# Second-layer layernorm statistics split between VectorE and GpSimd, with alternating in-place result buffers and a reciprocal-root refinement

A Trainium2 kernel in raw Bass, reviewed for correctness before it was run.

## The reference

~~~python
import numpy as np
import jax
import jax.numpy as jnp
def _softmax(x, axis=-1):
    return jax.nn.softmax(x, axis=axis)
def _gelu(x):
    return jax.nn.gelu(x, approximate=True)
def _silu(x):
    return jax.nn.silu(x)
def _sigmoid(x):
    return jax.nn.sigmoid(x)
def _layernorm(x, axis=-1, eps=1e-05):
    m = jnp.mean(x, axis=axis, keepdims=True)
    v = jnp.var(x, axis=axis, keepdims=True)
    return (x - m) / jnp.sqrt(v + eps)
def _scatter_add(tgt, idx, src, axis=0):
    return tgt.at[idx].add(src)
def _segment_sum(src, seg, n):
    return jax.ops.segment_sum(src, seg, n)
kernel_name = 'mk_adj_resnorm_d2_adj_r2_8fed75'
def setup_inputs(seed: int=0):
    np.random.seed(seed)
    _w = jnp.asarray
    def _rec_inputs():
        import jax
        import jax.numpy as jnp
        _gk = jax.random.key(seed)
        x = -0.0005207 + 1.001 * jax.random.normal(jax.random.fold_in(_gk, 1), (8192, 128), jnp.float32)
        _a = jax.random.bernoulli(jax.random.fold_in(_gk, 2), 0.000976562, (8192, 8192))
        _a = jnp.logical_or(_a, jnp.eye(8192, dtype=bool))
        _af = _a.astype(jnp.float32)
        _af = _af * jax.random.uniform(jax.random.fold_in(_gk, 3), (8192, 8192), jnp.float32, 0.05, 1)
        adj = _af
        return (x, adj)
    x, adj = _rec_inputs()
    def _L0_gnn_setup():
        import jax, jax.numpy as jnp
        import numpy as np
        IN_DIM = 128
        OUT_DIM = 128
        N = 8192
        key = jax.random.key(seed)
        k_x, k_adj, k_w, k_b = jax.random.split(key, 4)
        x = jax.random.normal(k_x, (N, IN_DIM), dtype=jnp.float32)
        adj = jax.random.uniform(k_adj, (N, N), dtype=jnp.float32)
        bound = 1.0 / np.sqrt(2 * IN_DIM)
        W = jax.random.uniform(k_w, (OUT_DIM, 2 * IN_DIM), dtype=jnp.float32, minval=-bound, maxval=bound)
        b = jax.random.uniform(k_b, (OUT_DIM,), dtype=jnp.float32, minval=-bound, maxval=bound)
        return {'x': x, 'adj': adj, 'W': W, 'b': b}
    _L0_gnn_all = _L0_gnn_setup()
    _L0_gnn_in = {k: v for k, v in _L0_gnn_all.items() if k in ('W', 'b')}
    del _L0_gnn_all
    def _L1_gnn_setup():
        import jax, jax.numpy as jnp
        import numpy as np
        ALPHA = 0.1
        N, F = (8192, 128)
        key = jax.random.key(seed)
        k1, k2, k3 = jax.random.split(key, 3)
        x = jax.random.normal(k1, (N, F), dtype=jnp.float32)
        adj = jax.random.uniform(k2, (N, N), dtype=jnp.float32)
        h = jax.random.normal(k3, (N, F), dtype=jnp.float32)
        return {'x': x, 'adj': adj, 'h': h}
    _L1_gnn_all = _L1_gnn_setup()
    _L1_gnn_in = {k: v for k, v in _L1_gnn_all.items() if k in ('h',)}
    del _L1_gnn_all
    return {'x': x, 'adj': adj, 'L0_gnn_W': _L0_gnn_in['W'], 'L0_gnn_b': _L0_gnn_in['b'], 'L1_gnn_h': _L1_gnn_in['h']}
def reference(x, adj, L0_gnn_W, L0_gnn_b, L1_gnn_h):
    import jax
    import jax.numpy as jnp
    def _L0_gnn_ref(x, adj, W, b):
        import jax, jax.numpy as jnp
        import numpy as np
        IN_DIM = 128
        OUT_DIM = 128
        N = 8192
        h_N = jnp.matmul(adj, x)
        h_cat = jnp.concatenate([x, h_N], axis=-1)
        out = jnp.maximum(jnp.einsum('nd,od->no', h_cat, W) + b, 0.0)
        return out
    def _L1_gnn_ref(x, adj, h):
        import jax, jax.numpy as jnp
        import numpy as np
        ALPHA = 0.1
        N, F = (8192, 128)
        return (1.0 - ALPHA) * (adj @ x) + ALPHA * h
    x = _layernorm(x + _L0_gnn_ref(x, adj, L0_gnn_W, L0_gnn_b), axis=-1)
    x = _layernorm(x + _L1_gnn_ref(x, adj, L1_gnn_h), axis=-1)
    return x
_drawn_inputs = setup_inputs
def setup_inputs(seed=0):
    import zlib
    import numpy as np
    out = dict(_drawn_inputs(seed))
    spreads = {}
    factors = {}
    for name, (base, spread) in spreads.items():
        noise = np.random.default_rng([zlib.crc32(name.encode()), seed]).standard_normal(out[name].shape)
        drawn = base * np.exp(spread * noise) if base else spread * noise
        out[name] = jnp.asarray(drawn.astype(out[name].dtype))
    for name, factor in factors.items():
        out[name] = (out[name] * factor).astype(out[name].dtype)
    return out
~~~

## The kernel before

This version passed the check below.

~~~python
from contextlib import ExitStack
import concourse.bass as bass
from concourse import mybir
F32 = mybir.dt.float32
F32R = mybir.dt.float32r
ALU = mybir.AluOpType
ACT = mybir.ActivationFunctionType
P = 128
NODES = 8192
FEAT = 128
GROUP = 512
GROUPS = NODES // GROUP
SUPERS = 8
PER_SUPER = GROUPS // SUPERS
LAG = GROUPS // 2
LAG_SUPER = SUPERS // 2
BLOCKS = GROUP // P
TILES = GROUPS
UNIT = 2 * GROUP
RAW_SLOTS = 4
SPLIT_SLOTS = 4
CHUNKS = 4
EPS = 1e-5
ALPHA = 0.1
CHAIN = 10
def second_pass_tiles(sup):
    return list(range((sup + LAG_SUPER if sup < LAG_SUPER else sup) * PER_SUPER, TILES))
class Body:
    def __init__(self, layer, sup, n, prev):
        self.layer, self.sup, self.n, self.prev = layer, sup, n, prev
        first = sup * PER_SUPER
        self.shared, self.extra = [], []
        if layer == 0:
            self.g = n
            own = list(range(first, TILES))
            self.shared = list(range(first))
            if sup < LAG_SUPER:
                self.base = n * (2 * TILES)
                self.stores = n
            else:
                self.extra = list(range(first - LAG, first))
                self.base = n * (2 * TILES + 2 * LAG) + (-LAG * 2 * LAG)
                self.stores = n * 2 + -LAG
        else:
            self.g = n - GROUPS
            own = second_pass_tiles(sup)
            before = PASS1_UNITS + sum(PER_SUPER * 2 * len(second_pass_tiles(s)) for s in range(sup))
            self.base = n * (2 * len(own)) + (before - (GROUPS + first) * 2 * len(own))
        self.tiles = ([("own", j) for j in own[:-2]] + [("shared", j) for j in self.shared[:-2]]
                      + [("extra", j) for j in self.extra] + [("shared", j) for j in self.shared[-2:]]
                      + [("own", j) for j in own[-2:]])
        self.units = 2 * len(self.tiles)
        self.after_extra = self.units - 8
        self.after_shared = self.units - 4
        self.late = layer == 1 and sup > 0
        if layer == 1:
            self.first2 = (self.base - PASS1_UNITS) // 2
    def slot(self, t):
        return t % RAW_SLOTS if self.layer == 0 else RING[(self.first2 + t) % len(RING)]
    def loaded(self, t):
        if self.layer == 0:
            return self.base * (16 // (2 * RAW_SLOTS)) + 16 * (t // RAW_SLOTS + 2)
        rounds = (self.first2 + t) // len(RING) + 1
        if self.slot(t) >= RAW_SLOTS:
            return 16 * rounds
        return 16 * (1 + PASS1_UNITS // (2 * RAW_SLOTS) + rounds)
PASS1_UNITS = GROUPS * 2 * TILES + (GROUPS - LAG) * 2 * LAG
UNITS = PASS1_UNITS + sum(PER_SUPER * 2 * len(second_pass_tiles(s)) for s in range(SUPERS))
RING = [4, 5, 6, 7, 8, 9, 0, 1, 10, 2, 3, 11]
def turns(eng, run, last_apart=False):
    for n in range(PER_SUPER):
        run(Body(0, 0, n, 0 if n else None))
    for sup in range(1, SUPERS - 1 if last_apart else SUPERS):
        with eng.Fori(sup * PER_SUPER, (sup + 1) * PER_SUPER) as n:
            run(Body(0, sup, n, 0))
    if last_apart:
        for n in range(GROUPS - PER_SUPER, GROUPS):
            run(Body(0, SUPERS - 1, n, 0))
    for n in range(GROUPS, 2 * GROUPS):
        run(Body(1, (n - GROUPS) // PER_SUPER, n, 1 if n > GROUPS else 0))
def positive(value):
    return not isinstance(value, int) or value > 0
def resnorm_kernel(nc, xp, xt, at, w, bias, ht, out, partial):
    ctx = ExitStack()
    with ctx:
        def sb(name, shape, dt=F32):
            return ctx.enter_context(nc.sbuf_tensor(name, shape, dt))
        def sem(name):
            return ctx.enter_context(nc.semaphore(name))
        y1 = sb("y1", [P, NODES], F32R)
        y2 = sb("y2", [P, NODES], F32R)
        y1f, y2f = (t[:, :].bitcast(F32) for t in (y1, y2))
        raw = sb("raw", [P, RAW_SLOTS, 2 * UNIT])
        a1 = sb("a1", [P, SPLIT_SLOTS, UNIT], F32R)
        a2 = sb("a2", [P, SPLIT_SLOTS, UNIT], F32R)
        a1f = a1[:, :, :].bitcast(F32)
        wt = sb("wt", [P, 2, FEAT])
        biasb = sb("biasb", [P, FEAT])
        side = sb("side", [P, GROUP])
        ident = side[:, :P]
        hT = sb("hT", [P, GROUP])
        sumT = sb("sumT", [P, GROUP])
        part = sb("part", [P, GROUP])
        xs = sb("xs", [P, GROUP])
        res = sb("res", [P, GROUP])
        nrm = sb("nrm", [P, GROUP])
        stats = sb("stats", [P, BLOCKS, 6])
        small = sb("small", [P, 13, BLOCKS])
        (msum, mdif, m2, mean, within, between, var, root, inv, half, root2, rstd, shift) = (
            small[:, k, :] for k in range(13))
        with nc.sbuf_tensor("xparts", [P, GROUPS, 2, GROUP], F32R) as xparts:
            pass
        spare = sb("spare", [P, GROUPS // 2, 2 * UNIT])
        xf = xparts[:, :, :, :].bitcast(F32)
        xflat = xf.rearrange("p g h c -> p (g h c)")
        acc = ctx.enter_context(nc.psum_tensor("acc", [P, 2 * GROUP], F32))
        acc2 = ctx.enter_context(nc.psum_tensor("acc2", [P, GROUP], F32))
        acc1 = ctx.enter_context(nc.psum_tensor("acc1", [P, GROUP], F32))
        z = ctx.enter_context(nc.psum_tensor("z", [P, GROUP], F32))
        const_loaded = sem("const_loaded")
        ident_zero = sem("ident_zero")
        ident_ready = sem("ident_ready")
        slot_loaded = [sem(f"slot_loaded{k}") for k in range(len(RING))]
        x1_ready = sem("x1_ready")
        x2_ready = sem("x2_ready")
        a1_ready = sem("a1_ready")
        a2_ready = sem("a2_ready")
        units_used = sem("units_used")
        xt_loaded = sem("xt_loaded")
        h_loaded = sem("h_loaded")
        xs_ready = sem("xs_ready")
        sum0_ready = sem("sum0_ready")
        sum1_ready = sem("sum1_ready")
        z_ready = sem("z_ready")
        chain = sem("chain")
        biased = sem("biased")
        root_ready = sem("root_ready")
        norm_ready = sem("norm_ready")
        y1_ready = sem("y1_ready")
        y2_ready = sem("y2_ready")
        part_ready = sem("part_ready")
        part_stored = sem("part_stored")
        part_loaded = sem("part_loaded")
        mid_loaded = sem("mid_loaded")
        mid_added = sem("mid_added")
        mid_ready = sem("mid_ready")
        out_stored = sem("out_stored")
        block = ctx.enter_context(nc.Block())
        def half_of(slot, half_):
            cols = slice(half_ * UNIT, (half_ + 1) * UNIT)
            return raw[:, slot, cols] if slot < RAW_SLOTS else spare[:, slot - RAW_SLOTS, cols]
        def chunk(tile, c, part_):
            return tile[:, c * (GROUPS // CHUNKS):(c + 1) * (GROUPS // CHUNKS), part_, :]
        def blocks(tile):
            return tile[:, :].rearrange("p (b f) -> p b f", b=BLOCKS)
        @block.sync
        def _(sp):
            for c in range(CHUNKS):
                sp.dma_start(raw[:, c, :], xp[c]).then_inc(slot_loaded[c], 16)
            ahead = [(g - GROUPS, j) for g in range(GROUPS, 2 * GROUPS)
                     for _, j in Body(1, (g - GROUPS) // PER_SUPER, g, 1).tiles]
            def second_pass_load(i):
                slot = RING[i % len(RING)]
                if i >= len(RING):
                    sp.wait_ge(a2_ready, PASS1_UNITS + 2 * (i - len(RING)) + 2)
                elif slot < RAW_SLOTS:
                    sp.wait_ge(a2_ready, PASS1_UNITS - 2 * (RAW_SLOTS - slot) + 2)
                else:
                    done = last_turn.tiles.index(("own" if slot == RING[-1] else "shared", 2 * (slot - RAW_SLOTS) + 1))
                    sp.wait_ge(units_used, last_turn.base + 2 * done + 2)
                    if slot == RING[-1]:
                        sp.wait_ge(xs_ready, GROUPS)
                tile = at[ahead[i][0], ahead[i][1]]
                place = raw[:, slot, :] if slot < RAW_SLOTS else spare[:, slot - RAW_SLOTS, :]
                sp.dma_start(place, tile).then_inc(slot_loaded[slot], 16)
            last_turn = Body(0, SUPERS - 1, GROUPS - 1, 0)
            early = RING.index(0)
            def turn(b):
                if b.layer == 1:
                    for t in range(len(b.tiles)):
                        if b.first2 + t >= early:
                            second_pass_load(b.first2 + t)
                    return
                for t, (kind, j) in enumerate(b.tiles):
                    tile = at[b.n + -LAG, j] if kind == "extra" else at[b.g, j]
                    sp.lower_val(tile.offset * 4)
                    if isinstance(b.n, int) and b.n == 0 and t < RAW_SLOTS:
                        sp.wait_ge(x2_ready, t + 1)
                    else:
                        sp.wait_ge(a2_ready, b.base + (2 * t - 2 * RAW_SLOTS + 2))
                    sp.dma_start(raw[:, b.slot(t), :], tile).then_inc(slot_loaded[b.slot(t)], 16)
                    if isinstance(b.n, int) and b.n == GROUPS - 1 and t >= 7 and t % 2 == 1 and (t - 7) // 2 < early:
                        second_pass_load((t - 7) // 2)
            turns(sp, turn, last_apart=True)
        @block.scalar
        def _(act):
            for c in range(CHUNKS):
                act.wait_ge(slot_loaded[c], 16)
                act.activation(chunk(xparts, c, 0), raw[:, c, :].rearrange("p (g c) -> p g c", g=GROUPS // CHUNKS),
                               ACT.Copy).then_inc(x1_ready, 1)
            def sum0_out(n):
                act.activation(sumT[:, :], acc[:, bass.ds(n % 2 * GROUP, GROUP)], ACT.Copy).then_inc(sum0_ready, 1)
            def root_step(n):
                act.wait_ge(chain, n * CHAIN + 5)
                act.activation(root, var, ACT.Sqrt).then_inc(root_ready, 1)
            def norm_step(n, layer):
                act.wait_ge(chain, n * CHAIN + CHAIN)
                if layer == 0:
                    if positive(n):
                        act.wait_ge(y2_ready, n)
                else:
                    act.wait_ge(y2_ready, GROUPS)
                    if positive(n - GROUPS):
                        act.wait_ge(out_stored, (n - GROUPS) * 16)
                for k in range(BLOCKS):
                    last = act.activation(blocks(nrm)[:, k, :], blocks(res)[:, k, :], ACT.Identity,
                                          bias=shift[:, k:k + 1], scale=rstd[:, k:k + 1])
                last.then_inc(norm_ready, 1)
            def y1_step(n):
                act.wait_ge(norm_ready, n + 1)
                act.activation(y1[:, bass.ds(n * GROUP, GROUP)], nrm[:, :], ACT.Copy).then_inc(y1_ready, 1)
            def turn(b):
                prev = b.n + -1
                for u in range(b.units):
                    if u % 2 == 0:
                        act.wait_ge(slot_loaded[b.slot(u // 2)], b.loaded(u // 2))
                    if not (isinstance(b.n, int) and b.n == 0 and u < SPLIT_SLOTS):
                        act.wait_ge(units_used, b.base + (u - SPLIT_SLOTS + 1))
                    act.activation(a1[:, u % SPLIT_SLOTS, :], half_of(b.slot(u // 2), u % 2),
                                   ACT.Copy).then_inc(a1_ready, 1)
                    if u == 2 and b.prev == 0:
                        act.wait_ge(units_used, b.base)
                        if positive(prev):
                            act.wait_ge(z_ready, prev)
                        sum0_out(prev)
                    if b.shared and not b.extra and u == b.after_shared + 2:
                        act.wait_ge(units_used, b.base + b.after_shared)
                        act.wait_ge(part_stored, b.stores * 16)
                        act.activation(part[:, :], acc1[:, :], ACT.Copy).then_inc(part_ready, 1)
                    if b.prev == 0:
                        if u == min(13, b.units - 1):
                            root_step(prev)
                        if u == min(19, b.units - 1):
                            norm_step(prev, 0)
                        if u == min(20, b.units - 1):
                            y1_step(prev)
                    if b.late:
                        if u == 0:
                            root_step(b.n + -2)
                        if u == 3:
                            norm_step(b.n + -2, 1)
            turns(act, turn)
            for n in (2 * GROUPS - 2, 2 * GROUPS - 1):
                root_step(n)
                norm_step(n, 1)
        @block.vector
        def _(dve):
            for c in range(CHUNKS):
                dve.wait_ge(x1_ready, c + 1)
                dve.tensor_tensor(chunk(xparts, c, 1), raw[:, c, :].rearrange("p (g c) -> p g c", g=GROUPS // CHUNKS),
                                  chunk(xf, c, 0), ALU.subtract).then_inc(x2_ready, 1)
            def sum1_out(n):
                dve.wait_ge(part_loaded, (n - GROUPS) * 16 + 16)
                dve.tensor_tensor(sumT[:, :], acc[:, bass.ds(n % 2 * GROUP, GROUP)], part[:, :],
                                  ALU.add).then_inc(sum1_ready, 1)
            def steps(n, layer, late=False):
                def done(ins):
                    ins.then_inc(chain, 1)
                def wait(k):
                    dve.wait_ge(chain, n * CHAIN + k)
                def bias_step():
                    if positive(n):
                        dve.wait_ge(norm_ready, n)
                    dve.wait_ge(const_loaded, 32)
                    dve.wait_ge(z_ready, n + 1)
                    dve.tensor_tensor(blocks(res), blocks(z), biasb[:, :].unsqueeze(1).broadcast_to([P, BLOCKS, FEAT]),
                                      ALU.add).then_inc(biased, 1)
                def step1():
                    dve.wait_ge(xs_ready, n + 1)
                    if layer == 0:
                        dve.wait_ge(biased, n + 1)
                        done(dve.scalar_tensor_tensor(res[:, :], res[:, :], 0.0, xs[:, :], ALU.max, ALU.add))
                    else:
                        dve.wait_ge(norm_ready, n)
                        dve.wait_ge(z_ready, n + 1)
                        done(dve.scalar_tensor_tensor(res[:, :], z[:, :], 1.0 - ALPHA, xs[:, :], ALU.mult, ALU.add))
                def step2():
                    wait(1)
                    for k in range(BLOCKS):
                        last = dve.bn_stats(stats[:, k, :], blocks(res)[:, k, :])
                    done(last)
                def step3():
                    wait(2)
                    dve.tensor_tensor(msum, stats[:, :, 1], stats[:, :, 4], ALU.add)
                    dve.tensor_tensor(mdif, stats[:, :, 1], stats[:, :, 4], ALU.subtract)
                    done(dve.tensor_tensor(m2, stats[:, :, 2], stats[:, :, 5], ALU.add))
                def step4():
                    wait(3)
                    dve.tensor_scalar(mean, msum, 0.5, None, ALU.mult)
                    dve.tensor_scalar(within, m2, 1.0 / FEAT, EPS, ALU.mult, ALU.add)
                    done(dve.scalar_tensor_tensor(between, mdif, 0.25, mdif, ALU.mult, ALU.mult))
                def step5():
                    wait(4)
                    done(dve.tensor_tensor(var, within, between, ALU.add))
                def step6():
                    dve.wait_ge(root_ready, n + 1)
                    done(dve.reciprocal(inv, root))
                def step7():
                    wait(6)
                    done(dve.scalar_tensor_tensor(half, inv, 0.5, var, ALU.mult, ALU.mult))
                def step8():
                    wait(7)
                    done(dve.scalar_tensor_tensor(root2, root, 0.5, half, ALU.mult, ALU.add))
                def step9():
                    wait(8)
                    done(dve.reciprocal(rstd, root2))
                def step10():
                    wait(9)
                    done(dve.scalar_tensor_tensor(shift, mean, -1.0, rstd, ALU.mult, ALU.mult))
                def split_step():
                    dve.wait_ge(y1_ready, n + 1)
                    at_n = bass.ds(n * GROUP, GROUP)
                    dve.tensor_tensor(y2[:, at_n], nrm[:, :], y1f[:, at_n], ALU.subtract).then_inc(y2_ready, 1)
                if layer == 0:
                    listed = [(7, bias_step), (8, step1), (9, step2), (10, step3), (11, step4), (12, step5),
                              (14, step6), (15, step7), (16, step8), (17, step9), (18, step10), (21, split_step)]
                elif late:
                    listed = [(1, step6), (1, step7), (1, step8), (2, step9), (2, step10)]
                else:
                    listed = [(3, step1), (4, step2), (5, step3), (6, step4), (7, step5)]
                return listed
            def turn(b):
                prev = b.n + -1
                todo = steps(prev, b.prev) if b.prev is not None else []
                if b.late:
                    todo = steps(b.n + -2, 1, late=True) + todo
                for u in range(b.units):
                    dve.wait_ge(a1_ready, b.base + (u + 1))
                    dve.tensor_tensor(a2[:, u % SPLIT_SLOTS, :],
                                      half_of(b.slot(u // 2), u % 2),
                                      a1f[:, u % SPLIT_SLOTS, :], ALU.subtract).then_inc(a2_ready, 1)
                    if u == 1 and b.prev == 1:
                        dve.wait_ge(units_used, b.base)
                        dve.wait_ge(z_ready, prev)
                        sum1_out(prev)
                    if b.extra and u == b.after_extra + 1:
                        dve.wait_ge(units_used, b.base + b.after_extra)
                        dve.wait_ge(mid_loaded, (b.n - LAG) * 16 + 16)
                        dve.tensor_tensor(part[:, :], acc2[:, :], part[:, :], ALU.add).then_inc(mid_added, 1)
                    if b.extra and u == b.after_extra + 2:
                        dve.wait_ge(mid_added, b.n - (LAG - 1))
                        dve.wait_ge(h_loaded, b.n * 32 + (16 - LAG * 32))
                        dve.scalar_tensor_tensor(part[:, :], hT[:, :], ALPHA / (1.0 - ALPHA), part[:, :],
                                                 ALU.mult, ALU.add).then_inc(mid_ready, 1)
                    if b.extra and u == b.after_shared + 2:
                        dve.wait_ge(units_used, b.base + b.after_shared)
                        dve.wait_ge(h_loaded, b.n * 32 + (32 - LAG * 32))
                        dve.wait_ge(part_stored, b.stores * 16 + 16)
                        dve.scalar_tensor_tensor(part[:, :], hT[:, :], ALPHA / (1.0 - ALPHA), acc1[:, :],
                                                 ALU.mult, ALU.add).then_inc(part_ready, 1)
                    for when, step in todo:
                        if min(when, b.units - 1) == u:
                            step()
            turns(dve, turn)
            dve.wait_ge(units_used, UNITS)
            dve.wait_ge(z_ready, 2 * GROUPS - 1)
            sum1_out(2 * GROUPS - 1)
            for n, late in ((2 * GROUPS - 2, True), (2 * GROUPS - 1, False), (2 * GROUPS - 1, True)):
                for _, step in steps(n, 1, late):
                    step()
        @block.tensor
        def _(pe):
            def x_parts(step):
                cols = slice(step % BLOCKS * FEAT, (step % BLOCKS + 1) * FEAT)
                return xparts[:, step // BLOCKS, 0, cols], xparts[:, step // BLOCKS, 1, cols]
            def y_parts(step):
                cols = slice(step * FEAT, (step + 1) * FEAT)
                return y1[:, cols], y2[:, cols]
            def three(dst, parts, slot, half_, first, last):
                w1, w2 = parts
                cols = slice(half_ * GROUP, (half_ + 1) * GROUP)
                pe.matmul(dst, w1, a1[:, slot, cols], start=first, stop=False)
                pe.matmul(dst, w2, a1[:, slot, cols], start=False, stop=False)
                return pe.matmul(dst, w1, a2[:, slot, cols], start=False, stop=last)
            def epilogue(n, layer):
                if layer == 0:
                    pe.wait_ge(const_loaded, 32)
                    pe.wait_ge(xt_loaded, n * 16 + 16)
                    pe.wait_ge(sum0_ready, n + 1)
                    for k in range(BLOCKS):
                        rows = slice(k * P, (k + 1) * P)
                        pe.matmul(z[:, rows], side[:, rows], wt[:, 0, :], start=True, stop=False)
                        last = pe.matmul(z[:, rows], sumT[:, rows], wt[:, 1, :], start=False, stop=True)
                else:
                    pe.wait_ge(ident_ready, 1)
                    pe.wait_ge(sum1_ready, n - (GROUPS - 1))
                    for k in range(BLOCKS):
                        rows = slice(k * P, (k + 1) * P)
                        last = pe.transpose(z[:, rows], sumT[:, rows], ident)
                last.then_inc(z_ready, 1)
            def turn(b):
                own = acc[:, bass.ds(b.n % 2 * GROUP, GROUP)]
                for t, (kind, j) in enumerate(b.tiles):
                    if isinstance(b.n, int) and b.n == 0 and j % (TILES // CHUNKS) == 0:
                        pe.wait_ge(x2_ready, j // (TILES // CHUNKS) + 1)
                    if kind == "shared" and j == b.shared[0]:
                        pe.wait_ge(y2_ready, b.shared[-1])
                        pe.wait_ge(part_ready, b.n - 1)
                    if kind == "shared" and j == b.shared[-1]:
                        pe.wait_ge(y2_ready, len(b.shared))
                    if b.layer == 1 and isinstance(b.n, int):
                        if t == 0:
                            pe.wait_ge(y2_ready, GROUPS - 1)
                        if j == GROUPS - 1:
                            pe.wait_ge(y2_ready, GROUPS)
                    for half_ in range(2):
                        u = 2 * t + half_
                        slot = u % SPLIT_SLOTS
                        pe.wait_ge(a2_ready, b.base + (u + 1))
                        for s in range(2):
                            step = j * BLOCKS + 2 * half_ + s
                            sub = (half_, s)
                            if kind == "extra":
                                last = three(acc2[:, :], y_parts(step), slot, s,
                                             (j, sub) == (b.extra[0], (0, 0)), (j, sub) == (b.extra[-1], (1, 1)))
                                continue
                            last = three(own, x_parts(step) if b.layer == 0 else y_parts(step), slot, s,
                                         (t, sub) == (0, (0, 0)), (t, sub) == (len(b.tiles) - 1, (1, 1)))
                            if kind == "shared":
                                last = three(acc1[:, :], y_parts(step), slot, s,
                                             (j, sub) == (b.shared[0], (0, 0)), (j, sub) == (b.shared[-1], (1, 1)))
                        last.then_inc(units_used, 1)
                    if b.prev == 1 - t:
                        epilogue(b.n + -1, b.prev)
            turns(pe, turn)
            pe.wait_ge(chain, (2 * GROUPS - 2) * CHAIN + 1)
            epilogue(2 * GROUPS - 1, 1)
        @block.gpsimd
        def _(pool):
            pool.dma_start(wt[:, :, :], w).then_inc(const_loaded, 16)
            pool.dma_start(biasb[:, :], bias).then_inc(const_loaded, 16)
            pool.memset(part[:, :], 0.0).then_inc(part_ready, 1)
            pool.wait_ge(part_ready, 1)
            for g in range(PER_SUPER):
                pool.dma_start(partial[g], part[:, :]).then_inc(part_stored, 16)
            pool.wait_ge(x2_ready, CHUNKS)
            def turn(b):
                first = isinstance(b.n, int) and b.n == 0
                at_g = bass.ds(b.g * GROUP, GROUP)
                if b.layer == 0:
                    if not first:
                        pool.wait_ge(z_ready, b.n)
                    pool.dma_start(side[:, :], xt[:, at_g]).then_inc(xt_loaded, 16)
                    if b.extra:
                        pool.dma_start(hT[:, :], ht[:, bass.ds(b.n * GROUP + -LAG * GROUP, GROUP)]).then_inc(h_loaded, 16)
                        pool.wait_ge(part_stored, b.stores * 16)
                        pool.dma_start(part[:, :], partial[b.n + -LAG]).then_inc(mid_loaded, 16)
                        pool.wait_ge(mid_ready, b.n - (LAG - 1))
                    if not first:
                        pool.wait_ge(chain, b.n * CHAIN + (1 - CHAIN))
                    pool.tensor_tensor(xs[:, :], xflat[:, bass.ds(b.g * (2 * GROUP), GROUP)],
                                       xflat[:, bass.ds(b.g * (2 * GROUP) + GROUP, GROUP)], ALU.add).then_inc(xs_ready, 1)
                    if b.extra:
                        pool.dma_start(partial[b.n + -LAG], part[:, :]).then_inc(part_stored, 16)
                        pool.dma_start(hT[:, :], ht[:, at_g]).then_inc(h_loaded, 16)
                    if b.shared:
                        pool.wait_ge(part_ready, b.n)
                        pool.dma_start(partial[b.g], part[:, :]).then_inc(part_stored, 16)
                else:
                    if isinstance(b.n, int) and b.n == GROUPS:
                        pool.wait_ge(z_ready, GROUPS)
                        pool.memset(ident, 0.0).then_inc(ident_zero, 1)
                        pool.wait_ge(ident_zero, 1)
                        pool.affine_select(out=ident, in_=ident, compare_op=ALU.not_equal, fill=1.0,
                                           base=0, pattern=[[-1, P]], channel_multiplier=1).then_inc(ident_ready, 1)
                        pool.wait_ge(part_stored, (GROUPS + GROUPS - LAG) * 16)
                    else:
                        pool.wait_ge(sum1_ready, b.n - GROUPS)
                    pool.dma_start(part[:, :], partial[b.g]).then_inc(part_loaded, 16)
                    if b.late:
                        store(b.n + -2)
                    pool.wait_ge(chain, b.n * CHAIN + (1 - CHAIN))
                    if isinstance(b.n, int) and b.n == GROUPS:
                        pool.wait_ge(y2_ready, GROUPS)
                    pool.tensor_tensor(xs[:, :], y1f[:, at_g], y2f[:, at_g], ALU.add).then_inc(xs_ready, 1)
            def store(n):
                pool.wait_ge(norm_ready, n + 1)
                pool.dma_start(out[n - GROUPS], blocks(nrm)).then_inc(out_stored, 16)
            turns(pool, turn)
            store(2 * GROUPS - 2)
            store(2 * GROUPS - 1)
            pool.wait_ge(out_stored, GROUPS * 16)
def kernel(x, adj, L0_gnn_W, L0_gnn_b, L1_gnn_h):
    import numpy as np
    import concourse.bacc as bacc
    from concourse.bass_utils import run_bass_kernel_spmd
    x, adj, w, b, h = (np.asarray(a) for a in (x, adj, L0_gnn_W, L0_gnn_b, L1_gnn_h))
    c = np.ascontiguousarray
    arrays = {
        "xp": c(x.reshape(CHUNKS, -1, P, FEAT).transpose(0, 2, 1, 3)).reshape(CHUNKS, P, -1),
        "xt": c(x.T),
        "ht": c(h.T),
        "at": c(adj.reshape(GROUPS, GROUP, TILES, BLOCKS, P).transpose(0, 2, 4, 3, 1)).reshape(
            GROUPS, TILES, P, BLOCKS * GROUP),
        "w": c(w.reshape(FEAT, 2, FEAT).transpose(2, 1, 0)),
        "bias": c(np.broadcast_to(b, (P, FEAT))),
    }
    nc = bacc.Bacc("TRN2", target_bir_lowering=False, num_devices=1)
    ins = {k: nc.dram_tensor(k, a.shape, mybir.dt.from_np(a.dtype), kind="ExternalInput").ap()
           for k, a in arrays.items()}
    out = nc.dram_tensor("out", (NODES, FEAT), F32, kind="ExternalOutput").ap()
    partial = nc.dram_tensor("partial", (GROUPS, P, GROUP), F32).ap()
    resnorm_kernel(nc, ins["xp"], ins["xt"], ins["at"], ins["w"], ins["bias"], ins["ht"],
                   out.rearrange("(g b p) f -> g p b f", g=GROUPS, b=BLOCKS), partial)
    r = run_bass_kernel_spmd(nc, [arrays], core_ids=[0])
    return r.results[0]["out"]
~~~

## The change

The change takes small layernorm operations off VectorE in the second pass, where short turns leave it little slack. The mean and variance steps and the refinement of the reciprocal root run on GpSimd, while VectorE keeps the residual add, `bn_stats` and one reciprocal. Scalar-tensor-tensor forms become plain `tensor_tensor` and `tensor_scalar`, and the Newton step now refines 1/sqrt directly, so one chain has 12 links. Second-layer results alternate between `res` and `nrm`, are normalised in place, and are stored under one semaphore per parity, so a store can overlap the next group.

~~~diff
--- before.py
+++ after.py
@@ -21,9 +21,9 @@
 SPLIT_SLOTS = 4
 CHUNKS = 4
 EPS = 1e-5
 ALPHA = 0.1
-CHAIN = 10
+CHAIN = 12
 def second_pass_tiles(sup):
     return list(range((sup + LAG_SUPER if sup < LAG_SUPER else sup) * PER_SUPER, TILES))
 class Body:
     def __init__(self, layer, sup, n, prev):
@@ -104,11 +104,11 @@
         xs = sb("xs", [P, GROUP])
         res = sb("res", [P, GROUP])
         nrm = sb("nrm", [P, GROUP])
         stats = sb("stats", [P, BLOCKS, 6])
-        small = sb("small", [P, 13, BLOCKS])
-        (msum, mdif, m2, mean, within, between, var, root, inv, half, root2, rstd, shift) = (
-            small[:, k, :] for k in range(13))
+        small = sb("small", [P, 15, BLOCKS])
+        (msum, mdif, m2, nmean, within, half, between, var, root, inv, square, term, factor, rstd, shift) = (
+            small[:, k, :] for k in range(15))
         with nc.sbuf_tensor("xparts", [P, GROUPS, 2, GROUP], F32R) as xparts:
             pass
         spare = sb("spare", [P, GROUPS // 2, 2 * UNIT])
         xf = xparts[:, :, :, :].bitcast(F32)
@@ -143,13 +143,50 @@
         part_loaded = sem("part_loaded")
         mid_loaded = sem("mid_loaded")
         mid_added = sem("mid_added")
         mid_ready = sem("mid_ready")
-        out_stored = sem("out_stored")
+        out_stored = [sem("even_out_stored"), sem("odd_out_stored")]
         block = ctx.enter_context(nc.Block())
         def half_of(slot, half_):
             cols = slice(half_ * UNIT, (half_ + 1) * UNIT)
             return raw[:, slot, cols] if slot < RAW_SLOTS else spare[:, slot - RAW_SLOTS, cols]
+        def norm_buffer(n):
+            return (res, nrm)[n % 2]
+        def moment_steps(eng, n):
+            def step3():
+                eng.wait_ge(chain, n * CHAIN + 2)
+                eng.tensor_tensor(msum, stats[:, :, 1], stats[:, :, 4], ALU.add)
+                eng.tensor_tensor(mdif, stats[:, :, 1], stats[:, :, 4], ALU.subtract)
+                eng.tensor_tensor(m2, stats[:, :, 2], stats[:, :, 5], ALU.add).then_inc(chain, 1)
+            def step4():
+                eng.wait_ge(chain, n * CHAIN + 3)
+                eng.tensor_scalar(nmean, msum, -0.5, None, ALU.mult)
+                eng.tensor_scalar(within, m2, 1.0 / FEAT, EPS, ALU.mult, ALU.add)
+                eng.tensor_scalar(half, mdif, 0.5, None, ALU.mult).then_inc(chain, 1)
+            def step5():
+                eng.wait_ge(chain, n * CHAIN + 4)
+                eng.tensor_tensor(between, half, half, ALU.mult).then_inc(chain, 1)
+            def step6():
+                eng.wait_ge(chain, n * CHAIN + 5)
+                eng.tensor_tensor(var, within, between, ALU.add).then_inc(chain, 1)
+            return [step3, step4, step5, step6]
+        def root_steps(eng, n):
+            def step8():
+                eng.wait_ge(chain, n * CHAIN + 7)
+                eng.tensor_tensor(square, inv, inv, ALU.mult).then_inc(chain, 1)
+            def step9():
+                eng.wait_ge(chain, n * CHAIN + 8)
+                eng.tensor_tensor(term, square, var, ALU.mult).then_inc(chain, 1)
+            def step10():
+                eng.wait_ge(chain, n * CHAIN + 9)
+                eng.tensor_scalar(factor, term, -0.5, 1.5, ALU.mult, ALU.add).then_inc(chain, 1)
+            def step11():
+                eng.wait_ge(chain, n * CHAIN + 10)
+                eng.tensor_tensor(rstd, factor, inv, ALU.mult).then_inc(chain, 1)
+            def step12():
+                eng.wait_ge(chain, n * CHAIN + 11)
+                eng.tensor_tensor(shift, nmean, rstd, ALU.mult).then_inc(chain, 1)
+            return [step8, step9, step10, step11, step12]
         def chunk(tile, c, part_):
             return tile[:, c * (GROUPS // CHUNKS):(c + 1) * (GROUPS // CHUNKS), part_, :]
         def blocks(tile):
             return tile[:, :].rearrange("p (b f) -> p b f", b=BLOCKS)
@@ -200,21 +237,20 @@
                                ACT.Copy).then_inc(x1_ready, 1)
             def sum0_out(n):
                 act.activation(sumT[:, :], acc[:, bass.ds(n % 2 * GROUP, GROUP)], ACT.Copy).then_inc(sum0_ready, 1)
             def root_step(n):
-                act.wait_ge(chain, n * CHAIN + 5)
+                act.wait_ge(chain, n * CHAIN + 6)
                 act.activation(root, var, ACT.Sqrt).then_inc(root_ready, 1)
             def norm_step(n, layer):
                 act.wait_ge(chain, n * CHAIN + CHAIN)
                 if layer == 0:
                     if positive(n):
                         act.wait_ge(y2_ready, n)
+                    before, after = res, nrm
                 else:
-                    act.wait_ge(y2_ready, GROUPS)
-                    if positive(n - GROUPS):
-                        act.wait_ge(out_stored, (n - GROUPS) * 16)
+                    before = after = norm_buffer(n)
                 for k in range(BLOCKS):
-                    last = act.activation(blocks(nrm)[:, k, :], blocks(res)[:, k, :], ACT.Identity,
+                    last = act.activation(blocks(after)[:, k, :], blocks(before)[:, k, :], ACT.Identity,
                                           bias=shift[:, k:k + 1], scale=rstd[:, k:k + 1])
                 last.then_inc(norm_ready, 1)
             def y1_step(n):
                 act.wait_ge(norm_ready, n + 1)
@@ -265,10 +301,8 @@
                                   ALU.add).then_inc(sum1_ready, 1)
             def steps(n, layer, late=False):
                 def done(ins):
                     ins.then_inc(chain, 1)
-                def wait(k):
-                    dve.wait_ge(chain, n * CHAIN + k)
                 def bias_step():
                     if positive(n):
                         dve.wait_ge(norm_ready, n)
                     dve.wait_ge(const_loaded, 32)
@@ -280,56 +314,32 @@
                     if layer == 0:
                         dve.wait_ge(biased, n + 1)
                         done(dve.scalar_tensor_tensor(res[:, :], res[:, :], 0.0, xs[:, :], ALU.max, ALU.add))
                     else:
-                        dve.wait_ge(norm_ready, n)
+                        dve.wait_ge(chain, n * CHAIN)
+                        if n - GROUPS < 2:
+                            dve.wait_ge(y2_ready, GROUPS)
+                        else:
+                            dve.wait_ge(out_stored[n % 2], (n - GROUPS) // 2 * 16)
                         dve.wait_ge(z_ready, n + 1)
-                        done(dve.scalar_tensor_tensor(res[:, :], z[:, :], 1.0 - ALPHA, xs[:, :], ALU.mult, ALU.add))
+                        done(dve.scalar_tensor_tensor(norm_buffer(n)[:, :], z[:, :], 1.0 - ALPHA, xs[:, :], ALU.mult, ALU.add))
                 def step2():
-                    wait(1)
+                    dve.wait_ge(chain, n * CHAIN + 1)
+                    source = res if layer == 0 else norm_buffer(n)
                     for k in range(BLOCKS):
-                        last = dve.bn_stats(stats[:, k, :], blocks(res)[:, k, :])
+                        last = dve.bn_stats(stats[:, k, :], blocks(source)[:, k, :])
                     done(last)
-                def step3():
-                    wait(2)
-                    dve.tensor_tensor(msum, stats[:, :, 1], stats[:, :, 4], ALU.add)
-                    dve.tensor_tensor(mdif, stats[:, :, 1], stats[:, :, 4], ALU.subtract)
-                    done(dve.tensor_tensor(m2, stats[:, :, 2], stats[:, :, 5], ALU.add))
-                def step4():
-                    wait(3)
-                    dve.tensor_scalar(mean, msum, 0.5, None, ALU.mult)
-                    dve.tensor_scalar(within, m2, 1.0 / FEAT, EPS, ALU.mult, ALU.add)
-                    done(dve.scalar_tensor_tensor(between, mdif, 0.25, mdif, ALU.mult, ALU.mult))
-                def step5():
-                    wait(4)
-                    done(dve.tensor_tensor(var, within, between, ALU.add))
-                def step6():
-                    dve.wait_ge(root_ready, n + 1)
-                    done(dve.reciprocal(inv, root))
-                def step7():
-                    wait(6)
-                    done(dve.scalar_tensor_tensor(half, inv, 0.5, var, ALU.mult, ALU.mult))
-                def step8():
-                    wait(7)
-                    done(dve.scalar_tensor_tensor(root2, root, 0.5, half, ALU.mult, ALU.add))
-                def step9():
-                    wait(8)
-                    done(dve.reciprocal(rstd, root2))
-                def step10():
-                    wait(9)
-                    done(dve.scalar_tensor_tensor(shift, mean, -1.0, rstd, ALU.mult, ALU.mult))
                 def split_step():
                     dve.wait_ge(y1_ready, n + 1)
                     at_n = bass.ds(n * GROUP, GROUP)
                     dve.tensor_tensor(y2[:, at_n], nrm[:, :], y1f[:, at_n], ALU.subtract).then_inc(y2_ready, 1)
+                def step7():
+                    dve.wait_ge(root_ready, n + 1)
+                    done(dve.reciprocal(inv, root))
                 if layer == 0:
-                    listed = [(7, bias_step), (8, step1), (9, step2), (10, step3), (11, step4), (12, step5),
-                              (14, step6), (15, step7), (16, step8), (17, step9), (18, step10), (21, split_step)]
-                elif late:
-                    listed = [(1, step6), (1, step7), (1, step8), (2, step9), (2, step10)]
-                else:
-                    listed = [(3, step1), (4, step2), (5, step3), (6, step4), (7, step5)]
-                return listed
+                    return ([(7, bias_step), (8, step1), (9, step2)] + list(zip((10, 11, 12, 12), moment_steps(dve, n)))
+                            + [(14, step7)] + list(zip((15, 15, 16, 17, 18), root_steps(dve, n))) + [(21, split_step)])
+                return [(1, step7)] if late else [(3, step1), (4, step2)]
             def turn(b):
                 prev = b.n + -1
                 todo = steps(prev, b.prev) if b.prev is not None else []
                 if b.late:
@@ -338,8 +348,11 @@
                     dve.wait_ge(a1_ready, b.base + (u + 1))
                     dve.tensor_tensor(a2[:, u % SPLIT_SLOTS, :],
                                       half_of(b.slot(u // 2), u % 2),
                                       a1f[:, u % SPLIT_SLOTS, :], ALU.subtract).then_inc(a2_ready, 1)
+                    for when, step in todo:
+                        if min(when, b.units - 1) == u:
+                            step()
                     if u == 1 and b.prev == 1:
                         dve.wait_ge(units_used, b.base)
                         dve.wait_ge(z_ready, prev)
                         sum1_out(prev)
@@ -357,11 +370,8 @@
                         dve.wait_ge(h_loaded, b.n * 32 + (32 - LAG * 32))
                         dve.wait_ge(part_stored, b.stores * 16 + 16)
                         dve.scalar_tensor_tensor(part[:, :], hT[:, :], ALPHA / (1.0 - ALPHA), acc1[:, :],
                                                  ALU.mult, ALU.add).then_inc(part_ready, 1)
-                    for when, step in todo:
-                        if min(when, b.units - 1) == u:
-                            step()
             turns(dve, turn)
             dve.wait_ge(units_used, UNITS)
             dve.wait_ge(z_ready, 2 * GROUPS - 1)
             sum1_out(2 * GROUPS - 1)
@@ -466,8 +476,11 @@
                     if b.shared:
                         pool.wait_ge(part_ready, b.n)
                         pool.dma_start(partial[b.g], part[:, :]).then_inc(part_stored, 16)
                 else:
+                    if b.late:
+                        for step in root_steps(pool, b.n - 2):
+                            step()
                     if isinstance(b.n, int) and b.n == GROUPS:
                         pool.wait_ge(z_ready, GROUPS)
                         pool.memset(ident, 0.0).then_inc(ident_zero, 1)
                         pool.wait_ge(ident_zero, 1)
@@ -476,21 +489,29 @@
                         pool.wait_ge(part_stored, (GROUPS + GROUPS - LAG) * 16)
                     else:
                         pool.wait_ge(sum1_ready, b.n - GROUPS)
                     pool.dma_start(part[:, :], partial[b.g]).then_inc(part_loaded, 16)
-                    if b.late:
-                        store(b.n + -2)
+                    if b.prev == 1:
+                        for step in moment_steps(pool, b.n - 1):
+                            step()
                     pool.wait_ge(chain, b.n * CHAIN + (1 - CHAIN))
                     if isinstance(b.n, int) and b.n == GROUPS:
                         pool.wait_ge(y2_ready, GROUPS)
                     pool.tensor_tensor(xs[:, :], y1f[:, at_g], y2f[:, at_g], ALU.add).then_inc(xs_ready, 1)
+                    if b.late:
+                        store(b.n - 2)
             def store(n):
                 pool.wait_ge(norm_ready, n + 1)
-                pool.dma_start(out[n - GROUPS], blocks(nrm)).then_inc(out_stored, 16)
+                pool.dma_start(out[n - GROUPS], blocks(norm_buffer(n))).then_inc(out_stored[n % 2], 16)
             turns(pool, turn)
+            for step in root_steps(pool, 2 * GROUPS - 2):
+                step()
             store(2 * GROUPS - 2)
+            for step in moment_steps(pool, 2 * GROUPS - 1) + root_steps(pool, 2 * GROUPS - 1):
+                step()
             store(2 * GROUPS - 1)
-            pool.wait_ge(out_stored, GROUPS * 16)
+            for stored in out_stored:
+                pool.wait_ge(stored, GROUPS // 2 * 16)
 def kernel(x, adj, L0_gnn_W, L0_gnn_b, L1_gnn_h):
     import numpy as np
     import concourse.bacc as bacc
     from concourse.bass_utils import run_bass_kernel_spmd
~~~

## The check

The check is the build for the chip, then a run in the instruction-level simulator with its race detector on. The run must end, and the outputs must be finite and agree with the reference within bounds. The ways it can end:

A. it passes
B. a data race: two accesses to the same memory (SBUF, PSUM or DRAM) that nothing orders, a PSUM bank conflict among them
C. a semaphore race: a wait that different increments can meet, or an increment or clear that is not ordered with a wait and can change what the wait sees
D. deadlock or hang: instructions wait on each other for ever, whether the build finds the cycle, the simulator stops, or the run times out
E. NaN or inf turns up in an output or on the way
F. wrong values: finite, but they differ from the reference by more than the check allows
G. a read of memory that was never written or still holds another tile's data, or an access out of bounds
H. the build refuses the kernel: no space, an operand or instruction that the hardware rules do not allow, or a check of the builder such as low-precision accumulation
I. the chip stops the program with an error

## The review, before the run

**Chain count.** Each group now makes 12 increments: step1, step2, four moment steps, step7 and five root steps. This matches `CHAIN = 12`. In the second layer `moment_steps` runs for 16..30 in turns 17..31 and for 31 in the tail. `root_steps` runs for 16..29 in turns 18..31 and for 30 and 31 in the tail. Step7 follows the same schedule as `root_steps`. No group is skipped or doubled.

**Two engines on `chain`.** Every increment waits for its predecessor. Second-layer step1 has `dve.wait_ge(chain, n * CHAIN)`. Step7 follows `root_ready`, which ScalarE raises only after `n * CHAIN + 6`. Steps 8 to 12 wait for +7 to +11. First-layer step1 follows `norm_ready` through `bias_step`. The increments are totally ordered, so no wait can be met by the wrong one.

**`rstd` and `shift`.** Second-layer step1 no longer waits for `norm_ready`, so this pair deserves the hardest look. GpSimd rewrites them for n-1 in turn n+1. Turn n ended with `store(b.n - 2)`, whose `pool.wait_ge(norm_ready, n + 1)` covers the ScalarE read for n-2. In the tail, `store(30)` stands before `root_steps(31)`. For group 16, step1 waits `y2_ready` at 16, which follows `norm_step(15)`. This is safe.

**Other small tiles.** `var`, `root`, `nmean`, `half` and `stats` for n are rewritten only after step1 of n, which follows the whole chain of n-1. ScalarE may read `rstd` and `shift` while GpSimd writes moments of the next group, but the rows of `small` are disjoint.

**`res` and `nrm`.** Groups 16 and 17 wait `y2_ready` at 16, which covers `norm_step(15)`, `y1_step(15)` and the last split. Later groups wait `out_stored[n % 2]` at `(n - GROUPS) // 2 * 16`. Group 18 waits for 16, from `store(16)`. Group 31 waits for 112, from the seven stores 17 to 29. A parity semaphore never has two stores in flight, because step1 of n waits for store n-2. The final waits are 128 each, from eight stores.

**GpSimd ordering.** The Trainium skill's GPSIMD Engine Reference says consecutive Pool instructions do not synchronise the eight cores. Each dependent step here waits on `chain`. Steps 3 and 4 raise it only on their third operation, but the three are independent, and a core works through its queue in order. VectorE already used this shape.

**Deadlock, turn n.** ScalarE's root at u=0 needs moments of n-2, which are GpSimd work of turn n-1. Step7 at u=1 needs that root. GpSimd then finishes `root_steps(n-2)`, which releases `norm_step` at u=3 and step1 of n-1. Step1 also needs xs(n-1) and store(n-3), both from GpSimd's turn n-1. `sum1_out` now follows step7 at u=1, but step7 needs nothing from it. In four-unit turns step1 and step2 both fall on u=3, after that unit's `a2`, so TensorE is still fed. In the first layer, moving the `todo` loop reorders nothing: its steps end at u=21 and the partial sums start at u=41. The tail resolves in the order root 30, step7, root_steps 30, step1 31.

**PSUM.** `z` is rewritten after `sum1_out` of the next group, or after `chain` 361 in the tail. The `acc` and `part` handshakes are unchanged.

**Numerics.** `inv * (1.5 - 0.5 * var * inv²)` is the correct Newton step. `nmean` is `-0.5 * msum`, and `(0.5 * mdif)²` equals the old `between`. EPS stays in `within`.

**Space.** The tensors sum to 212,816 bytes per partition, up 32. The skill's SBUF page gives about 208 KiB, or 212,992. This is tight: 176 bytes remain before padding and any builder constants.

**Least trust.** The SBUF margin comes first, then `tensor_scalar` on GpSimd, which this kernel had not issued before.

A 86%, B 4%, C 2%, D 2%, E 0.5%, F 1%, G 0.5%, H 3.5%, I 0.5%.

Forecast: A.

## The result

The version passed the check.

## An earlier try

An earlier version of this change failed with a semaphore race:

~~~text
SemaphoreRace: Pool (I-12466) increments semaphore 138:out_stored from 224 to 240 and is not ordered after DVE (I-6409)'s wait for it >= 224, which can be met by Pool (I-12454) (incremented it to 224) and also by this update: on hardware the wait may pass after either.
~~~

From that version to this one:

~~~diff
--- before.py
+++ after.py
@@ -144,7 +144,7 @@
         mid_loaded = sem("mid_loaded")
         mid_added = sem("mid_added")
         mid_ready = sem("mid_ready")
-        out_stored = sem("out_stored")
+        out_stored = [sem("even_out_stored"), sem("odd_out_stored")]
         block = ctx.enter_context(nc.Block())
         def half_of(slot, half_):
             cols = slice(half_ * UNIT, (half_ + 1) * UNIT)
@@ -319,7 +319,7 @@
                         if n - GROUPS < 2:
                             dve.wait_ge(y2_ready, GROUPS)
                         else:
-                            dve.wait_ge(out_stored, (n - GROUPS - 1) * 16)
+                            dve.wait_ge(out_stored[n % 2], (n - GROUPS) // 2 * 16)
                         dve.wait_ge(z_ready, n + 1)
                         done(dve.scalar_tensor_tensor(norm_buffer(n)[:, :], z[:, :], 1.0 - ALPHA, xs[:, :], ALU.mult, ALU.add))
                 def step2():
@@ -501,7 +501,7 @@
                         store(b.n - 2)
             def store(n):
                 pool.wait_ge(norm_ready, n + 1)
-                pool.dma_start(out[n - GROUPS], blocks(norm_buffer(n))).then_inc(out_stored, 16)
+                pool.dma_start(out[n - GROUPS], blocks(norm_buffer(n))).then_inc(out_stored[n % 2], 16)
             turns(pool, turn)
             for step in root_steps(pool, 2 * GROUPS - 2):
                 step()
@@ -509,7 +509,8 @@
             for step in moment_steps(pool, 2 * GROUPS - 1) + root_steps(pool, 2 * GROUPS - 1):
                 step()
             store(2 * GROUPS - 1)
-            pool.wait_ge(out_stored, GROUPS * 16)
+            for stored in out_stored:
+                pool.wait_ge(stored, GROUPS // 2 * 16)
 def kernel(x, adj, L0_gnn_W, L0_gnn_b, L1_gnn_h):
     import numpy as np
     import concourse.bacc as bacc
~~~

## Why

**Store semaphores.** The earlier try decides this place. It kept one `out_stored`, and step1 of group n waited `dve.wait_ge(out_stored, (n - GROUPS - 1) * 16)`. For n = 31 that is 14 · 16 = 224, meaning that stores 16 to 29 are done. Store 29 was the last to read `nrm`, which step1 of 31 overwrites. The next increment, 224 to 240, belongs to store 30. These are the numbers in the tool message.

Inside the loop that spacing held. In GpSimd's turn n+1, `moment_steps(pool, b.n - 1)` waits for step2 of n. Only at the end of that turn comes `store(b.n - 2)`, which stores n-1. So store n-1 was issued after step1 of n had passed its wait, and that wait had already covered store n-2.

The tail breaks the pattern. There `store(2 * GROUPS - 2)` follows `root_steps(pool, 2 * GROUPS - 2)` and precedes `moment_steps(pool, 2 * GROUPS - 1)`. Nothing between store 29 and store 30 waits for step1 of 31 or for store 29 to land. Both stores could be in flight on one counter. The Trainium skill's page DMA: Bandwidth & Descriptors describes the result: two transfers sharing a semaphore can fill each other's count.

The message's Pool numbers fit this reading. If each wait and each operation takes one number, I-12454 and I-12466 are twelve apart: five waits and five operations of `root_steps`, the `norm_ready` wait, and the store.

**Why the parity pair closes it.** Step1 of 31 now waits for `(n - GROUPS) // 2 * 16` = 112 on the odd semaphore, from stores 17, 19, 21, 23, 25, 27 and 29. The next odd increment is store 31. It waits for `norm_ready` of 31, which follows step1 of 31 through the chain, and so follows the wait. The same holds for every n from 18 on: the increment that follows a wait depends on the data written behind that wait. Each parity ends at 8 · 16 = 128, which the closing waits ask for.

Keeping the old threshold on the split semaphores would have hung. Step1 of 19 would ask for 32 on the odd semaphore, which holds only 16 until store 19 (not run).

**`chain`, now raised by two engines.** In the second layer each of the 12 increments waits for the count its predecessor left, or for `root_ready`, which is raised behind count 6; first-layer step1 is ordered through `norm_ready` and `bias_step`. Second-layer step1 no longer waits for `norm_ready`, so that of n+1 may move the count past `n * CHAIN + CHAIN` before ScalarE's `norm_step` has passed its wait. This is harmless, because step1 itself has `dve.wait_ge(chain, n * CHAIN)`. Its increment comes after the one ScalarE is waiting for. Two increments that were not ordered with each other would have been the same kind of fault as in `out_stored`.

**`rstd` and `shift`.** GpSimd overwrites them for n-1 in turn n+1. From n = 18 on, it passed `pool.wait_ge(norm_ready, n + 1)` for n-2 in the `store` that ends turn n; for group 16, step1 waits for `y2_ready` at 16, which follows `norm_step` of 15. In the tail, store 30 stands before `root_steps` of 31. ScalarE's own queue gives a second order: `root_step` of 31 comes after `norm_step` of 30, and `root_steps` of 31 wait, through step7, for the `root_ready` it raises.

**`res` and `nrm` at the layer change.** Groups 16 and 17 wait `dve.wait_ge(y2_ready, GROUPS)`, after the last first-layer reads of both.

**Numbers.** `factor` is 1.5 - 0.5 · var · inv², the Newton step for 1/sqrt(var). `half` squared equals the old `between`.

**Not settled.** The pass shows that bounds and space hold, but gives no error figures and no margin. No run shows whether only reordering the tail would also have cured the earlier race.

## On a chip

The simulator pass does not show how accurate the chip's square root is before the Newton step; the skill's ScalarE: Activation LUTs page measures up to 58 ULP over [1,2), and no run here measures the refined result on a chip. `step3` and `step4` on GpSimd raise `chain` only on their third operation, and nothing shown tests on hardware that the first two have landed by then, though the skill's GPSIMD Engine Reference has each core finish its share of one instruction before starting the next.

## The review in hindsight

The forecast was right, and the store semaphores were judged by the argument that the earlier try confirms: "A parity semaphore never has two stores in flight, because step1 of n waits for store n-2." The count for group 31, "112, from the seven stores 17 to 29", falls on the very wait that raced in the single-semaphore form.

The `chain` section used a sound criterion too, "Every increment waits for its predecessor". That covers step1 of the next group and the increments behind it, which can run ahead of ScalarE's wait. The review did not name that overtaking. Its doubts about space and about `tensor_scalar` on GpSimd were closed by the pass.

## What to carry to other kernels

When a second buffer lets a wait trail the newest store by one, check whether that newest store can raise the same semaphore before the wait has passed. Trace the loop's tail separately, because a wait that ordered things inside the loop may be missing there. Here one semaphore per buffer made the next increment depend on the data written behind the wait; when splitting, check that dependence for each wait and recompute every threshold and the closing total.
